# A change to a kernel

A Trainium2 kernel in raw Bass. Each change is traced through the code before it is run; then its result is given, and at the end why.

## The inputs

The reference program's inputs, by name, type and shape:

~~~text
x: float32 [64, 64, 1024]
cond_128: float32 [64, 128]
fside_S_0: float32 [64]
L0_cond_weight: float32 [64, 16, 9]
L0_cond_c_weight: float32 [64, 128]
L0_ffn_kernel: float32 [1024, 1024]
L0_ffn_bias: float32 [1024]
~~~

## The kernel

This version passes the check below.

~~~python
from contextlib import ExitStack
import concourse.bass as bass
from concourse import mybir
ALU = mybir.AluOpType
ACT = mybir.ActivationFunctionType
F32 = mybir.dt.float32
F32R = mybir.dt.float32r
BF16 = mybir.dt.bfloat16
I16 = mybir.dt.int16
AX_X = mybir.AxisListType.X
P = 128
N, C, L = 64, 64, 1024
GROUPS, TAPS, C_DIM = 4, 9, 128
CG = C // GROUPS
Q = P // CG
BLOCKS = L // Q
WIN = BLOCKS + 1
PAD = TAPS // 2
NS = P // CG
TILES = N // NS * GROUPS
F = 1024
HALF = 512
NH = HALF // BLOCKS
JH = HALF // P
TINY = 2.0 ** -126
LAG, LATE, CATCH_UP = 2, 5, (10, 15, 20)
XWIN, XSPLIT, LEVELS, YRING, ORING, RSRING = 4, 3, 6, 6, 6, 8
KB = F // P
K_INT = 4
ACT_K = (0, 1, 4, 5, 6, 7)
DVE_K = (2, 3)
WHOLE = 28
WARM = 2
LAST = TILES - 1
def build(nc, xw, xr, wt, cond_t, cw_t, cond_bias, ker, bias, out):
    with ExitStack() as ctx:
        def sb(name, shape, dt):
            return ctx.enter_context(nc.sbuf_tensor(name, shape, dt))
        def ps(name, shape, dt=F32):
            return ctx.enter_context(nc.psum_tensor(name, shape, dt))
        def sem(name):
            return ctx.enter_context(nc.semaphore(name))
        ident = sb("ident", [P, P], F32)
        ident_b = sb("ident_b", [P, P], BF16)
        ones = sb("ones", [P, P], F32)
        mask = sb("mask", [P, NS], F32)
        mask_q = sb("mask_q", [P, NS], F32)
        same = sb("same", [P, CG], F32)
        same_b = sb("same_b", [P, Q, CG], F32)
        warm = sb("warm", [P, 2], F32)
        select = sb("select", [P, N], F32R)
        w_raw = sb("w_raw", [P, 2, Q, GROUPS, CG], F32)
        w_hi = sb("w_hi", [P, 2, GROUPS, Q, CG], F32R)
        w_lo = sb("w_lo", [P, 2, GROUPS, Q, CG], F32R)
        condt = sb("condt", [C_DIM, N], F32)
        cond2 = sb("cond2", [C_DIM, 2, N], F32)
        cwt = sb("cwt", [C_DIM, C], F32)
        cbias = sb("cbias", [1, C], F32)
        ctx_r = sb("ctx_r", [P, C], F32R)
        ctx2 = sb("ctx2", [P, GROUPS, Q, CG], F32R)
        k_raw = sb("k_raw", [P, KB, Q * P], F32)
        k_max = sb("k_max", [P, KB], F32)
        k_scale = sb("k_scale", [P, KB], F32)
        k_inv = sb("k_inv", [P, KB], F32)
        k_int = sb("k_int", [P, K_INT, Q * P], I16)
        k_scale_b = sb("k_scale_b", [P, F], F32)
        kq = sb("kq", [P, Q, F], BF16)
        b_row = sb("b_row", [P, F], F32)
        b_stat = sb("b_stat", [P, 4], F32)
        b_int = sb("b_int", [P, F], I16)
        bq = sb("bq", [P, F], F32)
        xwin = sb("xwin", [P, XWIN, NS * WIN], F32)
        x_hi = sb("x_hi", [P, XSPLIT, NS, WIN], F32R)
        x_lo = sb("x_lo", [P, XSPLIT, NS, WIN], F32R)
        col_max = sb("col_max", [P, 2, NS, Q], F32)
        inv8 = sb("inv8", [P, 2, NS], F32)
        picked = sb("picked", [P, 2, NS], F32)
        row_scale = sb("row_scale", [P, RSRING], F32)
        a_int = sb("a_int", [P, 2, NS * BLOCKS], I16)
        a_t = sb("a_t", [P, LEVELS, Q, NS, CG], BF16)
        y = sb("y", [P, YRING, F], F32)
        y_max = sb("y_max", [P, 2], F32)
        last_max = sb("last_max", [P, 2], F32)
        y_scale = sb("y_scale", [P, 2], F32)
        y_inv = sb("y_inv", [P, 2], F32)
        y_int = sb("y_int", [P, 2, F], I16)
        o_sb = sb("o_sb", [P, ORING, F], F32)
        conv_ps = ps("conv_ps", [P, 2, 2, HALF])
        dense_ps = ps("dense_ps", [P, 2, HALF])
        small_ps = ps("small_ps", [P, HALF])
        spread_ps = small_ps[:, 0:NS * Q]
        cmax_ps = small_ps[:, NS * Q:NS * Q + NS]
        rmax_ps = small_ps[:, NS * Q + NS:NS * Q + 2 * NS]
        turn_ps = ps("turn_ps", [P, NS, P], I16)
        turn_f32 = turn_ps[:].rearrange("b j p -> b (j p)").bitcast(F32)
        s = {name: sem(name) for name in (
            "cond_in", "b_in", "ones_made", "ident_made", "ident_b_made", "warm_made",
            "mask_made", "mask_q_made", "same_made", "same_b_made", "select_made", "cond_made", "ctx_mm",
            "ctx_rounded", "ctx_made", "w_hi_made", "w_lo_made",
            "k_max_made", "k_scale_made", "k_inv_made", "k_rounded_dve", "k_rounded_act",
            "k_turned", "k_taken", "b_max_made", "b_scale_made", "b_inv_made",
            "b_rounded", "b_made",
            "hi_made", "lo_made", "conv_made", "col_max_made", "col_max_masked",
            "max_spread", "row_max_made", "picked_made", "inv_made", "a_rounded", "a_rounded_dve", "a_turned",
            "a_made", "dense_made0", "dense_made1", "scaled0", "scaled1", "biased0", "biased1", "biased_last", "biased0_pool",
            "y_max_made", "y_scale_made", "y_inv_made", "y_rounded", "y_dequantised", "o_made", "last_max", "last_rounded", "last_made")}
        w_in = [sem(f"w_in{i}") for i in range(2)]
        xwin_in = [sem(f"xwin_in{i}") for i in range(XWIN)]
        k_in = [sem(f"k_in{i}") for i in range(KB // 2)]
        x_in = [sem(f"x_in{i}") for i in range(ORING)]
        stored = [sem(f"stored{i}") for i in range(ORING)]
        def conv_cols(at):
            return conv_ps[:, at].rearrange("p h (n b) -> p (h n) b", b=BLOCKS)
        block = ctx.enter_context(nc.Block())
        def wait(eng, name, value):
            if value > 0:
                eng.wait_ge(s[name] if isinstance(name, str) else name, value)
        def there(t):
            return 0 <= t < TILES
        def half(h):
            return slice(h * HALF, (h + 1) * HALF)
        def second_step(t):
            return t + LATE - sum(t >= t0 for t0 in CATCH_UP)
        def seconds(k):
            return [t for t in range(TILES) if second_step(t) == k]
        def outs(k):
            return [t for t in seconds(k - 2) if t < LAST]
        def pool_adds(t, h):
            return t < LAST and (h == 1 or t > LAST - 3)
        def dense_bank(t, h):
            return conv_ps[:, (LAST + 1) % 2, h, :] if t == LAST - 1 else dense_ps[:, h, :]
        def nth(t, ring):
            return 16 * (t // ring + 1)
        def k_bank(user):
            if user == 2:
                return turn_f32
            return dense_ps[:, 0 if user in (0, 3) else 1, :]
        K_USERS = (0, 1, "scale0", 2, 3, 4, 5, 6, 7, "scale1")
        def k_taken_of(what):
            return K_USERS.index(what) + 1 if what in K_USERS else 0
        @block.sync
        def _(sp):
            def load_k(pair):
                sp.dma_start(k_raw[:, 2 * pair:2 * pair + 2, :],
                             ker[2 * pair:2 * pair + 2].rearrange("f p d -> p f d")
                             ).then_inc(k_in[pair], 16)
            def load_xwin(t):
                wait(sp, "lo_made", t - XWIN + 1)
                sp.dma_start(xwin[:, t % XWIN, :], xw[t]).then_inc(xwin_in[t % XWIN], 16)
            for ch in range(2):
                sp.dma_start(w_raw[:, ch].rearrange("p q g o -> p (q g o)"), wt[ch]
                             ).then_inc(w_in[ch], 16)
            load_xwin(0)
            load_k(0)
            load_k(1)
            load_xwin(1)
            load_xwin(2)
            sp.dma_start(b_row[:], bias.partition_broadcast(P)).then_inc(s["b_in"], 16)
            load_xwin(3)
            load_k(2)
            load_k(3)
            def load_x(t):
                at = t % ORING
                if t >= ORING:
                    sp.wait_ge(stored[at], nth(t - ORING, ORING))
                sp.dma_start(o_sb[:, at, :], xr[t]).then_inc(x_in[at], 16)
            def store(t):
                sp.wait_ge(s["o_made"], t + 1)
                sp.dma_start(out[t], o_sb[:, t % ORING, :]).then_inc(stored[t % ORING], 16)
            def store_last():
                for h in range(2):
                    sp.wait_ge(s["last_made"], h + 1)
                    sp.dma_start(out[LAST][:, half(h)], o_sb[:, LAST % ORING, half(h)]
                                 ).then_inc(stored[LAST % ORING], 16)
            for k in range(1, second_step(LAST) + 3):
                if XWIN <= k + XWIN - 1 < TILES:
                    load_xwin(k + XWIN - 1)
                if there(k - 3):
                    load_x(k - 3)
                for t in outs(k - 1):
                    store(t)
            store_last()
            for at in range(ORING):
                sp.wait_ge(stored[at], nth(LAST - (LAST - at) % ORING, ORING)
                           + 16 * (at == LAST % ORING))
        @block.gpsimd
        def _(pool):
            pool.memset(ones[:], 1.0).then_inc(s["ones_made"], 1)
            pool.wait_ge(s["ones_made"], 1)
            pool.affine_select(out=ident[:], in_=ones[:], compare_op=ALU.is_equal, fill=0.0,
                               base=0, pattern=[[-1, P]], channel_multiplier=1
                               ).then_inc(s["ident_made"], 1)
            def split_w(ch):
                pool.wait_ge(s["w_hi_made"], ch + 1)
                pool.tensor_tensor(w_lo[:, ch], w_raw[:, ch].rearrange("p q g o -> p g q o"),
                                   w_hi[:, ch].bitcast(F32), ALU.subtract
                                   ).then_inc(s["w_lo_made"], 1)
            def split(t):
                wait(pool, "hi_made", t + 1)
                wait(pool, "k_rounded_dve", 2 if t == 1 else 0)
                wait(pool, "conv_made", t - XSPLIT + 1)
                at = t % XSPLIT
                pool.tensor_tensor(x_lo[:, at].rearrange("p n b -> p (n b)"),
                                   xwin[:, t % XWIN, :],
                                   x_hi[:, at].bitcast(F32).rearrange("p n b -> p (n b)"),
                                   ALU.subtract).then_inc(s["lo_made"], 1)
            def add_bias(t, h):
                wait(pool, f"scaled{h}", t + 1)
                wait(pool, "b_made", 1)
                pool.tensor_tensor(y[:, t % YRING, half(h)], y[:, t % YRING, half(h)],
                                   bq[:, half(h)], ALU.add
                                   ).then_inc(s["biased1" if h else "biased0_pool"], 1)
            def add_x(t):
                at = t % ORING
                wait(pool, "y_dequantised", t + 1)
                pool.wait_ge(x_in[at], nth(t, ORING))
                pool.tensor_tensor(o_sb[:, at, :], y[:, t % YRING, :], o_sb[:, at, :], ALU.add
                                   ).then_inc(s["o_made"], 1)
            for ch in range(2):
                split_w(ch)
            for t in range(2):
                split(t)
            for k in range(second_step(LAST) + 2):
                for t in seconds(k - 1):
                    for h in range(2):
                        if pool_adds(t, h):
                            add_bias(t, h)
                if there(k + 2):
                    split(k + 2)
                for t in outs(k):
                    add_x(t)
        @block.scalar
        def _(act):
            act.dma_start(condt[:], cond_t).then_inc(s["cond_in"], 16)
            act.dma_start(cwt[:], cw_t).then_inc(s["cond_in"], 16)
            act.dma_start(cbias[:], cond_bias.unsqueeze(0)).then_inc(s["cond_in"], 16)
            act.wait_ge(s["ones_made"], 1)
            act.activation(warm[:], ones[:, 0:2], ACT.Copy, scale=ones[:, 2:3]
                           ).then_inc(s["warm_made"], 1)
            act.wait_ge(s["ident_made"], 1)
            act.copy(ident_b[:], ident[:]).then_inc(s["ident_b_made"], 1)
            for part in range(2):
                rows = slice(part * N, (part + 1) * N)
                act.copy(select[rows, :], ident[rows, rows]).then_inc(s["select_made"], 1)
            act.wait_ge(s["cond_in"], 48)
            act.copy(cond2[:], condt[:].unsqueeze(1).to_broadcast([C_DIM, 2, N])
                     ).then_inc(s["cond_made"], 1)
            for ch in range(2):
                act.wait_ge(w_in[ch], 16)
                act.copy(w_hi[:, ch], w_raw[:, ch].rearrange("p q g o -> p g q o")
                         ).then_inc(s["w_hi_made"], 1)
            def round_x(t):
                wait(act, xwin_in[t % XWIN], nth(t, XWIN))
                wait(act, "conv_made", t - XSPLIT + 1)
                wait(act, "lo_made", t - XSPLIT + 1)
                act.copy(x_hi[:, t % XSPLIT].rearrange("p n b -> p (n b)"),
                         xwin[:, t % XWIN, :]).then_inc(s["hi_made"], 1)
            def k_round(fb):
                act.wait_ge(s["k_inv_made"], fb // 2 + 1)
                act.activation(k_int[:, fb % K_INT], k_raw[:, fb, :], ACT.Copy,
                               scale=k_inv[:, fb:fb + 1]).then_inc(s["k_rounded_act"], 1)
            def k_take(user):
                act.wait_ge(s["k_turned"], user + 1)
                what = K_USERS[user]
                if what in ("scale0", "scale1"):
                    ins = act.copy(k_scale_b[:, half(int(what[-1]))], k_bank(user))
                else:
                    ins = act.copy(kq[:, :, what * P:(what + 1) * P],
                                   k_bank(user).bitcast(I16).rearrange("b (q f) -> b q f", q=Q))
                ins.then_inc(s["k_taken"], 1)
            def bias_levels():
                act.wait_ge(s["b_inv_made"], 1)
                act.activation(b_int[:], b_row[:], ACT.Copy, scale=b_stat[:, 2:3]
                               ).then_inc(s["b_rounded"], 1)
                act.wait_ge(s["b_rounded"], 1)
                act.activation(bq[:], b_int[:], ACT.Copy, scale=b_stat[:, 1:2]
                               ).then_inc(s["b_made"], 1)
            def take_levels(t):
                wait(act, "a_turned", t + 1)
                wait(act, "dense_made0", t - LEVELS + 1)
                wait(act, "dense_made1", t - LEVELS + 1)
                act.copy(a_t[:, t % LEVELS].rearrange("b q j o -> b j q o"),
                         turn_ps[:].rearrange("b j (q o) -> b j q o", q=Q)
                         ).then_inc(s["a_made"], 1)
            def round_levels(t):
                at = t % 2
                if t < WHOLE:
                    return
                wait(act, "inv_made", t + 1)
                wait(act, "a_turned", t - 1)
                for n in range(NS // 2, NS):
                    ins = act.activation(a_int[:, at, n * BLOCKS:(n + 1) * BLOCKS],
                                         conv_cols(at)[:, n, :], ACT.Copy,
                                         scale=inv8[:, at, n:n + 1])
                ins.then_inc(s["a_rounded"], 1)
            def quantise(t):
                wait(act, "y_inv_made", t + 1)
                wait(act, "y_dequantised", t - 1)
                act.activation(y_int[:, t % 2], y[:, t % YRING, :], ACT.Copy,
                               scale=y_inv[:, t % 2:t % 2 + 1]).then_inc(s["y_rounded"], 1)
                wait(act, "y_rounded", t + 1)
                act.activation(y[:, t % YRING, :], y_int[:, t % 2], ACT.Copy,
                               scale=y_scale[:, t % 2:t % 2 + 1]).then_inc(s["y_dequantised"], 1)
            def quantise_last():
                at = LAST % 2
                wait(act, "y_inv_made", LAST + 1)
                wait(act, "y_dequantised", LAST - 1)
                for h in range(2):
                    act.activation(y_int[:, at, half(h)], y[:, LAST % YRING, half(h)], ACT.Copy,
                                   scale=y_inv[:, at:at + 1]).then_inc(s["last_rounded"], 1)
            round_x(0)
            k_round(0)
            k_round(1)
            round_x(1)
            for user in range(5):
                k_take(user)
            round_x(2)
            take_levels(0)
            round_x(3)
            take_levels(1)
            round_x(4)
            bias_levels()
            take_levels(2)
            round_x(5)
            k_round(4)
            k_round(5)
            k_take(5)
            take_levels(3)
            k_take(6)
            round_x(6)
            k_round(6)
            k_round(7)
            k_take(7)
            take_levels(4)
            k_take(8)
            k_take(9)
            round_x(7)
            for k in range(6, second_step(LAST) + 2):
                if there(k - 1):
                    take_levels(k - 1)
                if there(k + 2):
                    round_x(k + 2)
                for t in outs(k)[:1]:
                    quantise(t)
                if there(k):
                    round_levels(k)
                for t in outs(k)[1:]:
                    quantise(t)
            quantise_last()
        @block.tensor
        def _(pe):
            def warm_up():
                for i in range(WARM):
                    pe.matmul(turn_f32.rearrange("p (i f) -> p i f", f=P), ident[:],
                              ident[:].unsqueeze(1).to_broadcast([P, JH, P]),
                              start=True, stop=True)
            pe.wait_ge(s["ident_made"], 1)
            warm_up()
            pe.wait_ge(s["cond_made"], 1)
            pe.matmul(small_ps[:, 0:C], cond2[:].rearrange("d p n -> d (p n)"), cwt[:],
                      start=True, stop=False)
            pe.matmul(small_ps[:, 0:C], ones[0:1, :], cbias[:], start=False, stop=True
                      ).then_inc(s["ctx_mm"], 1)
            warm_up()
            def terms(t, pairs):
                at, g, x_at = t % 2, t % GROUPS, t % XSPLIT
                for x, w in pairs:
                    if x is x_lo:
                        wait(pe, "lo_made", t + 1)
                    if t == 0 and w is w_lo:
                        pe.wait_ge(s["w_lo_made"], 2)
                    for ch in range(2):
                        for hs in range(2):
                            mm = pe.matmul(
                                conv_ps[:, at, hs, :].rearrange("p (n b) -> p n b", n=NH),
                                w[:, ch, g].rearrange("p q o -> p (q o)"),
                                x[:, x_at, hs * NH:(hs + 1) * NH, ch:ch + BLOCKS],
                                start=False, stop=False, skip_group_check=True)
                return mm
            def conv_start(t):
                at, g, n0 = t % 2, t % GROUPS, t // GROUPS * NS
                wait(pe, "a_rounded_dve", t - 1)
                wait(pe, "a_rounded", t - 1 - WHOLE)
                wait(pe, "hi_made", t + 1)
                for hs in range(2):
                    ns = slice(n0 + hs * NH, n0 + (hs + 1) * NH)
                    pe.matmul(
                        conv_ps[:, at, hs, :].rearrange("p (n b) -> p n b", n=NH),
                        ctx2[:, g].rearrange("k q o -> k (q o)"),
                        select[:, ns].unsqueeze(2).to_broadcast([P, NH, BLOCKS]),
                        start=True, stop=False, skip_group_check=True)
                terms(t, ((x_hi, w_hi),))
            def conv_rest(t):
                terms(t, ((x_hi, w_lo), (x_lo, w_hi))).then_inc(s["conv_made"], 1)
            def conv(t):
                conv_start(t)
                conv_rest(t)
            def spread_max(t):
                wait(pe, "col_max_masked", t + 1)
                if t == 0:
                    pe.wait_ge(s["same_b_made"], 1)
                pe.matmul(spread_ps, same_b[:].rearrange("p q o -> p (q o)"),
                          col_max[:, t % 2].rearrange("p n q -> p (n q)"),
                          start=True, stop=True).then_inc(s["max_spread"], 1)
            def turn_levels(t):
                wait(pe, "a_rounded_dve", t + 1)
                wait(pe, "a_rounded", t + 1 - WHOLE)
                wait(pe, "a_made", t)
                if t == 0:
                    pe.wait_ge(s["k_taken"], k_taken_of("scale0"))
                for j in range(NS):
                    mm = pe.transpose(turn_ps[:, j, :].bitcast(BF16),
                                      a_int[:, t % 2, j * BLOCKS:(j + 1) * BLOCKS].bitcast(BF16),
                                      ident_b[:])
                mm.then_inc(s["a_turned"], 1)
            def dense(t, h):
                wait(pe, "a_made", t + 1)
                if t < LAST - 1:
                    wait(pe, "scaled1" if h else "biased0", t)
                elif t == LAST:
                    wait(pe, f"scaled{h}", t - 1)
                if t == 0:
                    pe.wait_ge(s["k_taken"], len(K_USERS) * (h + 1) // 2)
                for q in range(Q):
                    mm = pe.matmul(dense_bank(t, h),
                                   a_t[:, t % LEVELS, q].rearrange("b j o -> b (j o)"),
                                   kq[:, q, half(h)], start=(q == 0), stop=(q == Q - 1))
                mm.then_inc(s[f"dense_made{h}"], 1)
            def k_turn(user):
                wait(pe, "k_taken", user if user >= 5 else (0, 0, 0, 1, 2)[user])
                what = K_USERS[user]
                if what in ("scale0", "scale1"):
                    h = int(what[-1])
                    pe.wait_ge(s["k_inv_made"], 2 * (h + 1))
                    for j in range(JH):
                        f = h * JH + j
                        mm = pe.matmul(k_bank(user)[:, j * P:(j + 1) * P],
                                       k_scale[:, f:f + 1].to_broadcast([P, P]), ident[:],
                                       start=True, stop=True)
                else:
                    if what in ACT_K:
                        pe.wait_ge(s["k_rounded_act"], ACT_K.index(what) + 1)
                    else:
                        pe.wait_ge(s["k_rounded_dve"], DVE_K.index(what) + 1)
                    for q in range(Q):
                        mm = pe.transpose(
                            k_bank(user).bitcast(BF16)[:, q * P:(q + 1) * P],
                            k_int[:, what % K_INT, q * P:(q + 1) * P].bitcast(BF16), ident_b[:])
                mm.then_inc(s["k_turned"], 1)
            pe.wait_ge(s["ident_b_made"], 1)
            pe.wait_ge(s["select_made"], 2)
            pe.wait_ge(s["ctx_made"], 2)
            def k_turns(first, last):
                for user in range(first, last + 1):
                    k_turn(user)
            conv(0)
            k_turns(0, 2)
            conv_start(1)
            spread_max(0)
            k_turns(3, 4)
            conv_rest(1)
            turn_levels(0)
            conv_start(2)
            spread_max(1)
            conv_rest(2)
            turn_levels(1)
            dense(0, 0)
            conv_start(3)
            spread_max(2)
            conv_rest(3)
            turn_levels(2)
            dense(1, 0)
            conv_start(4)
            spread_max(3)
            conv_rest(4)
            k_turn(5)
            turn_levels(3)
            k_turn(6)
            dense(2, 0)
            conv_start(5)
            spread_max(4)
            conv_rest(5)
            k_turn(7)
            turn_levels(4)
            k_turn(8)
            dense(3, 0)
            k_turn(9)
            spread_max(5)
            dense(0, 1)
            for k in range(6, TILES):
                again = seconds(k)
                conv(k)
                turn_levels(k - 1)
                if len(again) == 2:
                    dense(again[0], 1)
                dense(k - LAG, 0)
                spread_max(k)
                dense(again[-1], 1)
            dense(LAST - 1, 0)
            turn_levels(LAST)
            dense(LAST - 1, 1)
            dense(LAST, 0)
            dense(LAST, 1)
        @block.vector
        def _(dve):
            dve.wait_ge(s["ident_made"], 1)
            dve.tensor_reduce(mask[:], ident[:].rearrange("p (q o) -> p q o", q=Q), AX_X, ALU.add
                              ).then_inc(s["mask_made"], 1)
            dve.tensor_reduce(same[:], ident[:].rearrange("p (q o) -> p o q", q=Q), AX_X, ALU.add
                              ).then_inc(s["same_made"], 1)
            dve.wait_ge(s["mask_made"], 1)
            dve.tensor_scalar(mask_q[:], mask[:], 1.0 / 127, None, ALU.mult
                              ).then_inc(s["mask_q_made"], 1)
            dve.wait_ge(s["same_made"], 1)
            dve.tensor_copy(same_b[:], same[:].unsqueeze(1).to_broadcast([P, Q, CG])
                            ).then_inc(s["same_b_made"], 1)
            dve.wait_ge(s["ctx_mm"], 1)
            dve.tensor_copy(ctx_r[:], small_ps[:, 0:C]).then_inc(s["ctx_rounded"], 1)
            dve.wait_ge(s["ctx_rounded"], 1)
            dve.tensor_copy(ctx2[0:N], ctx_r[0:N].bitcast(F32).rearrange("k (g o) -> k g o", g=GROUPS)
                            .unsqueeze(2).to_broadcast([N, GROUPS, Q, CG])
                            ).then_inc(s["ctx_made"], 1)
            dve.tensor_tensor(
                ctx2[N:P],
                small_ps[N:P, 0:C].rearrange("k (g o) -> k g o", g=GROUPS)
                .unsqueeze(2).to_broadcast([N, GROUPS, Q, CG]),
                ctx_r[N:P].bitcast(F32).rearrange("k (g o) -> k g o", g=GROUPS)
                .unsqueeze(2).to_broadcast([N, GROUPS, Q, CG]), ALU.subtract
                ).then_inc(s["ctx_made"], 1)
            def k_levels(pair):
                fs = slice(2 * pair, 2 * pair + 2)
                dve.wait_ge(k_in[pair], 16)
                dve.tensor_reduce(k_max[:, fs], k_raw[:, fs, :], AX_X, ALU.max,
                                  apply_absolute_value=True).then_inc(s["k_max_made"], 1)
                dve.wait_ge(s["k_max_made"], pair + 1)
                for fb in (2 * pair, 2 * pair + 1):
                    dve.tensor_scalar(k_scale[:, fb:fb + 1], k_max[:, fb:fb + 1], 1.0 / 127, TINY,
                                      ALU.mult, ALU.max).then_inc(s["k_scale_made"], 1)
                dve.wait_ge(s["k_scale_made"], 2 * pair + 2)
                dve.reciprocal(k_inv[:, fs], k_scale[:, fs]).then_inc(s["k_inv_made"], 1)
                dve.wait_ge(s["k_inv_made"], pair + 1)
                for fb in (2 * pair, 2 * pair + 1):
                    if fb in DVE_K:
                        wait(dve, "k_taken", k_taken_of(fb - K_INT))
                        dve.tensor_scalar(k_int[:, fb % K_INT], k_raw[:, fb, :],
                                          k_inv[:, fb:fb + 1], None, ALU.mult
                                          ).then_inc(s["k_rounded_dve"], 1)
            def bias_scale():
                dve.wait_ge(s["b_in"], 16)
                dve.tensor_reduce(b_stat[:, 0:1], b_row[:], AX_X, ALU.max,
                                  apply_absolute_value=True).then_inc(s["b_max_made"], 1)
                dve.wait_ge(s["b_max_made"], 1)
                dve.tensor_scalar(b_stat[:, 1:2], b_stat[:, 0:1], 1.0 / 32767, TINY, ALU.mult,
                                  ALU.max).then_inc(s["b_scale_made"], 1)
                dve.wait_ge(s["b_scale_made"], 1)
                dve.reciprocal(b_stat[:, 2:3], b_stat[:, 1:2]).then_inc(s["b_inv_made"], 1)
            def scale_half(t, h):
                wait(dve, f"dense_made{h}", t + 1)
                if pool_adds(t, h):
                    wait(dve, "o_made", t - YRING + 1)
                    to = y[:, t % YRING, half(h)]
                else:
                    to = dense_bank(t, h)
                dve.scalar_tensor_tensor(out=to, in0=dense_bank(t, h),
                                         scalar=row_scale[:, t % RSRING:t % RSRING + 1],
                                         in1=k_scale_b[:, half(h)],
                                         op0=ALU.mult, op1=ALU.mult).then_inc(s[f"scaled{h}"], 1)
            def add_bias(t, h):
                wait(dve, f"scaled{h}", t + 1)
                wait(dve, "b_made", 1)
                wait(dve, "o_made", t - YRING + 1)
                dve.tensor_tensor(y[:, t % YRING, half(h)], dense_ps[:, h, :], bq[:, half(h)],
                                  ALU.add).then_inc(s["biased_last" if h else "biased0"], 1)
            def column_max(t):
                wait(dve, "conv_made", t + 1)
                dve.tensor_reduce(cmax_ps,
                                  conv_ps[:, t % 2].rearrange("p h (n b) -> p (h n) b", b=BLOCKS),
                                  AX_X, ALU.max, apply_absolute_value=True
                                  ).then_inc(s["col_max_made"], 1)
                wait(dve, "col_max_made", t + 1)
                wait(dve, "max_spread", t - 1)
                if t == 0:
                    dve.wait_ge(s["mask_q_made"], 1)
                dve.scalar_tensor_tensor(out=col_max[:, t % 2],
                                         in0=cmax_ps.unsqueeze(2).to_broadcast([P, NS, Q]),
                                         scalar=127 * TINY,
                                         in1=mask_q[:].unsqueeze(1).to_broadcast([P, NS, Q]),
                                         op0=ALU.max, op1=ALU.mult
                                         ).then_inc(s["col_max_masked"], 1)
            def levels(t):
                at, r_at = t % 2, t % RSRING
                wait(dve, "max_spread", t + 1)
                dve.tensor_reduce(rmax_ps, spread_ps.rearrange("p (n q) -> p n q", q=Q),
                                  AX_X, ALU.max).then_inc(s["row_max_made"], 1)
                wait(dve, "row_max_made", t + 1)
                dve.reciprocal(inv8[:, at], rmax_ps).then_inc(s["inv_made"], 1)
                wait(dve, "scaled1", t - RSRING + 1)
                dve.tensor_tensor_reduce(out=picked[:, at], in0=rmax_ps, in1=mask[:],
                                         scale=1.0, scalar=0.0, op0=ALU.mult, op1=ALU.add,
                                         accum_out=row_scale[:, r_at:r_at + 1]
                                         ).then_inc(s["picked_made"], 1)
                wait(dve, "inv_made", t + 1)
                wait(dve, "a_turned", t - 1)
                mine = NS if t < WHOLE else NS // 2
                dve.tensor_tensor(a_int[:, at, 0:mine * BLOCKS]
                                  .rearrange("p (n b) -> p n b", b=BLOCKS),
                                  conv_cols(at)[:, 0:mine, :],
                                  inv8[:, at, 0:mine].unsqueeze(2)
                                  .to_broadcast([P, mine, BLOCKS]), ALU.mult
                                  ).then_inc(s["a_rounded_dve"], 1)
            def scale_of(t):
                at = slice(t % 2, t % 2 + 1)
                wait(dve, "y_max_made", t + 1)
                wait(dve, "y_dequantised", t - 1)
                dve.tensor_scalar(y_scale[:, at], y_max[:, at], 1.0 / 127, TINY, ALU.mult,
                                  ALU.max).then_inc(s["y_scale_made"], 1)
                wait(dve, "y_scale_made", t + 1)
                dve.reciprocal(y_inv[:, at], y_scale[:, at]).then_inc(s["y_inv_made"], 1)
            def out_scale(t):
                at = slice(t % 2, t % 2 + 1)
                if pool_adds(t, 0):
                    wait(dve, "biased0_pool", t - LAST + 3)
                else:
                    wait(dve, "biased0", t + 1)
                wait(dve, "biased1", t + 1)
                dve.tensor_reduce(y_max[:, at], y[:, t % YRING, :], AX_X, ALU.max,
                                  apply_absolute_value=True).then_inc(s["y_max_made"], 1)
                scale_of(t)
            def add_x_last():
                at, o_at = LAST % 2, LAST % ORING
                dve.wait_ge(x_in[o_at], nth(LAST, ORING))
                for h in range(2):
                    dve.wait_ge(s["last_rounded"], h + 1)
                    dve.scalar_tensor_tensor(out=o_sb[:, o_at, half(h)], in0=y_int[:, at, half(h)],
                                             scalar=y_scale[:, at:at + 1],
                                             in1=o_sb[:, o_at, half(h)],
                                             op0=ALU.mult, op1=ALU.add
                                             ).then_inc(s["last_made"], 1)
            def maximum_last(h):
                wait(dve, "biased_last" if h else "biased0", 1 if h else LAST - 1)
                dve.tensor_reduce(last_max[:, h:h + 1], y[:, LAST % YRING, half(h)], AX_X, ALU.max,
                                  apply_absolute_value=True).then_inc(s["last_max"], 1)
            def out_scale_last():
                at = slice(LAST % 2, LAST % 2 + 1)
                dve.wait_ge(s["last_max"], 2)
                dve.tensor_reduce(y_max[:, at], last_max[:], AX_X, ALU.max
                                  ).then_inc(s["y_max_made"], 1)
                scale_of(LAST)
            k_levels(0)
            k_levels(1)
            column_max(0)
            bias_scale()
            levels(0)
            column_max(1)
            levels(1)
            column_max(2)
            scale_half(0, 0)
            levels(2)
            add_bias(0, 0)
            column_max(3)
            k_levels(2)
            scale_half(1, 0)
            levels(3)
            add_bias(1, 0)
            column_max(4)
            k_levels(3)
            scale_half(2, 0)
            levels(4)
            add_bias(2, 0)
            for k in range(5, TILES):
                again = seconds(k)
                column_max(k)
                if len(again) == 2:
                    scale_half(again[0], 1)
                for t in outs(k):
                    out_scale(t)
                scale_half(k - LAG, 0)
                levels(k)
                if not pool_adds(k - LAG, 0):
                    add_bias(k - LAG, 0)
                scale_half(again[-1], 1)
            out_scale(LAST - 3)
            scale_half(LAST - 1, 0)
            scale_half(LAST - 1, 1)
            out_scale(LAST - 2)
            scale_half(LAST, 0)
            add_bias(LAST, 0)
            maximum_last(0)
            out_scale(LAST - 1)
            scale_half(LAST, 1)
            add_bias(LAST, 1)
            maximum_last(1)
            out_scale_last()
            add_x_last()
def kernel(x, cond_128, fside_S_0, L0_cond_weight, L0_cond_c_weight, L0_ffn_kernel, L0_ffn_bias):
    import numpy as np
    import concourse.bacc as bacc
    from concourse.bass_utils import run_bass_kernel_spmd
    x = np.asarray(x).reshape(N // NS, NS, GROUPS, CG, L)
    padded = np.pad(x, ((0, 0),) * 4 + ((PAD, PAD),))
    windows = padded.reshape(N // NS, NS, GROUPS, CG, WIN, Q)[..., ::-1].transpose(0, 2, 5, 3, 1, 4)
    taps = np.asarray(L0_cond_weight).reshape(GROUPS, CG, CG, TAPS)[..., ::-1].transpose(2, 3, 0, 1)
    taps = np.pad(taps.reshape(CG, TAPS, C), ((0, 0), (Q - 1, Q - 1), (0, 0)))
    toeplitz = np.stack([np.stack([taps[:, Q * (1 - ch) + u:Q * (1 - ch) + u + Q]
                                   for u in range(Q)]) for ch in range(2)])
    turned = np.asarray(L0_ffn_kernel).reshape(P, Q, KB, P).transpose(2, 3, 1, 0)
    arrays = {
        "x_windows": windows.reshape(TILES, P, NS * WIN),
        "x_rows": x.transpose(0, 2, 1, 3, 4).reshape(TILES, P, L),
        "taps": toeplitz.reshape(2, P, Q * C),
        "cond_t": np.asarray(cond_128).T,
        "c_weight_t": np.asarray(L0_cond_c_weight).T,
        "cond_bias": np.asarray(fside_S_0),
        "ffn_kernel": turned.reshape(KB, P, Q * P),
        "ffn_bias": np.asarray(L0_ffn_bias),
    }
    arrays = {k: np.ascontiguousarray(v) for k, v in arrays.items()}
    nc = bacc.Bacc("TRN2", target_bir_lowering=False, num_devices=1)
    args = [nc.dram_tensor(k, v.shape, mybir.dt.from_np(v.dtype), kind="ExternalInput").ap()
            for k, v in arrays.items()]
    out = nc.dram_tensor("out", (TILES, P, F), F32, kind="ExternalOutput").ap()
    build(nc, *args, out)
    got = run_bass_kernel_spmd(nc, [arrays], core_ids=[0]).results[0]["out"]
    return np.ascontiguousarray(got.reshape(N // NS, GROUPS, NS, CG, F).transpose(0, 2, 1, 3, 4)
                                ).reshape(N, C, F)
~~~

## The check

Each version is built for the chip and then run in the instruction-level simulator with its race detector on. The run must end, and the outputs must be finite and agree with the reference within bounds. A version can fail by a data race, a semaphore race, a deadlock, NaN or inf, wrong values, a read of memory that it has not written, or a refusal by the build. The simulator fills memory that was never written with NaN and refuses most reads of bytes that still belong to an earlier tile.

## Change 1, to the kernel above

~~~diff
--- before.py
+++ after.py
@@ -102,7 +102,7 @@
             "b_rounded", "b_made",
             "hi_made", "lo_made", "conv_made", "col_max_made", "col_max_masked",
             "max_spread", "row_max_made", "picked_made", "inv_made", "a_rounded", "a_rounded_dve", "a_turned",
-            "a_made", "dense_made0", "dense_made1", "scaled0", "scaled1", "biased0", "biased1", "biased_last", "biased0_pool",
+            "a_made", "dense_made0", "dense_made1", "scaled0", "scaled1", "biased0", "biased1", "biased_last",
             "y_max_made", "y_scale_made", "y_inv_made", "y_rounded", "y_dequantised", "o_made", "last_max", "last_rounded", "last_made")}
         w_in = [sem(f"w_in{i}") for i in range(2)]
         xwin_in = [sem(f"xwin_in{i}") for i in range(XWIN)]
@@ -124,9 +124,9 @@
         def seconds(k):
             return [t for t in range(TILES) if second_step(t) == k]
         def outs(k):
-            return [t for t in seconds(k - 2) if t < LAST]
+            return [t for t in seconds(k - 1) if t < LAST]
         def pool_adds(t, h):
-            return t < LAST and (h == 1 or t > LAST - 3)
+            return h == 1 and t < LAST - 1
         def dense_bank(t, h):
             return conv_ps[:, (LAST + 1) % 2, h, :] if t == LAST - 1 else dense_ps[:, h, :]
         def nth(t, ring):
@@ -209,7 +209,7 @@
                 wait(pool, "b_made", 1)
                 pool.tensor_tensor(y[:, t % YRING, half(h)], y[:, t % YRING, half(h)],
                                    bq[:, half(h)], ALU.add
-                                   ).then_inc(s["biased1" if h else "biased0_pool"], 1)
+                                   ).then_inc(s["biased1"], 1)
             def add_x(t):
                 at = t % ORING
                 wait(pool, "y_dequantised", t + 1)
@@ -418,7 +418,7 @@
                 if t < LAST - 1:
                     wait(pe, "scaled1" if h else "biased0", t)
                 elif t == LAST:
-                    wait(pe, f"scaled{h}", t - 1)
+                    wait(pe, "scaled1" if h else "biased0", t - 1)
                 if t == 0:
                     pe.wait_ge(s["k_taken"], len(K_USERS) * (h + 1) // 2)
                 for q in range(Q):
@@ -618,11 +618,11 @@
                 dve.reciprocal(y_inv[:, at], y_scale[:, at]).then_inc(s["y_inv_made"], 1)
             def out_scale(t):
                 at = slice(t % 2, t % 2 + 1)
-                if pool_adds(t, 0):
-                    wait(dve, "biased0_pool", t - LAST + 3)
+                wait(dve, "biased0", t + 1)
+                if pool_adds(t, 1):
+                    wait(dve, "biased1", t + 1)
                 else:
-                    wait(dve, "biased0", t + 1)
-                wait(dve, "biased1", t + 1)
+                    wait(dve, "biased_last", t - LAST + 2)
                 dve.tensor_reduce(y_max[:, at], y[:, t % YRING, :], AX_X, ALU.max,
                                   apply_absolute_value=True).then_inc(s["y_max_made"], 1)
                 scale_of(t)
@@ -637,7 +637,7 @@
                                              op0=ALU.mult, op1=ALU.add
                                              ).then_inc(s["last_made"], 1)
             def maximum_last(h):
-                wait(dve, "biased_last" if h else "biased0", 1 if h else LAST - 1)
+                wait(dve, "biased_last" if h else "biased0", 2 if h else TILES)
                 dve.tensor_reduce(last_max[:, h:h + 1], y[:, LAST % YRING, half(h)], AX_X, ALU.max,
                                   apply_absolute_value=True).then_inc(s["last_max"], 1)
             def out_scale_last():
@@ -676,12 +676,11 @@
                     out_scale(t)
                 scale_half(k - LAG, 0)
                 levels(k)
-                if not pool_adds(k - LAG, 0):
-                    add_bias(k - LAG, 0)
+                add_bias(k - LAG, 0)
                 scale_half(again[-1], 1)
-            out_scale(LAST - 3)
-            scale_half(LAST - 1, 0)
-            scale_half(LAST - 1, 1)
+            for h in range(2):
+                scale_half(LAST - 1, h)
+                add_bias(LAST - 1, h)
             out_scale(LAST - 2)
             scale_half(LAST, 0)
             add_bias(LAST, 0)
~~~

### Trace

1. The diff, in order.
 - Semaphore list: `biased0_pool` goes.
 - `outs(k)` becomes `seconds(k - 1)`, so store, `add_x`, `quantise` and `out_scale` shift one step earlier.
 - `pool_adds` becomes `h == 1 and t < LAST - 1`. Half 0 of tiles 29 and 30, and half 1 of tile 30, leave Pool.
 - Pool `add_bias` increments `biased1` only.
 - `dense(LAST, 0)` waits on `biased0` instead of `scaled0`.
 - `out_scale` waits on `biased0`, plus `biased1` or `biased_last`.
 - `maximum_last` waits for 2 and `TILES`.
 - DVE loop: `add_bias(k - LAG, 0)` is unconditional.
 - DVE tail: `out_scale(LAST - 3)` goes, and `scale_half` plus `add_bias` for tile 30 run over both halves.

2. Constants: TILES = 32, LAST = 31, NS = 8, Q = 8, YRING = ORING = 6. `second_step(t)` is t+5 up to 9, t+4 for 10..14, t+3 for 15..19 and t+2 from 20. So `seconds(14)` = [9, 10], `seconds(18)` = [14, 15], `seconds(22)` = [19, 20]; `seconds(31)` = [29] and `seconds(32)` = [30].

3. Does the earlier `outs` drop or repeat a tile? In the DVE loop k = 5..31, `outs(5)` is empty, `outs(6)` = [0], `outs(15)` = [9, 10] and `outs(31)` = `seconds(30)` = [28]. The removed `out_scale(LAST - 3)` was tile 28, now covered inside the loop; tiles 29 and 30 follow in the tail. ACT runs k = 6..34, with `outs(6)` = [0] and `outs(33)` = [30]. Pool runs to 34. Sync stores `outs(k - 1)` for k up to 35, with tile 30 at k = 34. Each tile is handled once.

4. Does the earlier step close a cycle? At Pool step k the order is `add_bias(t, 1)` for `seconds(k-1)`, `split(k + 2)`, `add_x(t)` for the same t. `add_x` waits on `y_dequantised`, from ACT step k, which waits on `y_inv_made`, from DVE step k. DVE step k needs `conv_made` k+1, whose `lo_made` k+1 came from Pool step k-2. Its `biased1` t+1 comes from the Pool `add_bias` earlier in that step, fed by `scale_half(again[-1], 1)` in DVE step k-1. ACT runs `round_x(k + 2)` before `quantise`, so `split(k + 2)` is not blocked. For k = 6: t = 0, all producers lie at steps 5 or 6. For k = 15: `out_scale(10)` needs `y_dequantised` 9, tiles 0..8, from earlier steps. No cycle is found.

5. Ring of `y`. DVE `add_bias(t, 0)` at step t+2 waits `o_made` t-5, that is `add_x` of tile t-6, at Pool step `second_step(t-6)+1`, at most t. The wait orders the reuse and is reachable. `o_sb` reuse stays under `stored`: `load_x(k - 3)` waits for the store of tile k-9, issued by sync step k-2 at the latest.

6. Counts of `biased0`: tiles 0, 1, 2 before the loop, then k = 5..31 gives tiles 3..29. After the loop it stands at 30, the tail's `add_bias(30, 0)` makes 31, and `add_bias(31, 0)` makes 32. `maximum_last(0)` waits 32. `biased_last` gets tile 30 and then tile 31; `out_scale(30)` waits 30 - 31 + 2 = 1 and `maximum_last(1)` waits 2. `biased1` gets tiles 0..29, and `out_scale(29)` waits 30. All are reachable. No use of `biased0_pool` remains.

7. Where do the scaled values of tile 30 lie? `dense_bank(30, h)` is `conv_ps[:, 32 % 2, h, :]` = `conv_ps[:, 0, h, :]`. `pool_adds(30, h)` is false for both halves, so `scale_half(30, h)` takes `to = dense_bank(t, h)` and scales in place in conv_ps bank (0, h). Before the change, half 0 and half 1 of tile 30 went to `y` and Pool added the bias there.

8. What does the new `add_bias(LAST - 1, h)` read? The DVE function, untouched by the diff, says `dve.tensor_tensor(y[:, t % YRING, half(h)], dense_ps[:, h, :], bq[:, half(h)], ALU.add)`. It names `dense_ps`, not `dense_bank(t, h)`. For tiles up to 29 and for 31 the two are the same bank; for tile 30 they are not. So tile 30's scaled product is never read, and `y[:, 0, half(h)]` receives whatever lies in `dense_ps[:, h, :]`.

9. Is that read ordered against PE? PE's tail is `dense(30, 0)`, `turn_levels(31)`, `dense(30, 1)`, `dense(31, 0)`, `dense(31, 1)`. `dense(31, 0)` writes `dense_ps[:, 0, :]` and waits `biased0` at t - 1 = 30. That value is reached by `add_bias(29, 0)` in DVE step 31, before `add_bias(30, 0)` raises it to 31. Its other wait, `a_made` 32, comes from ACT after `turn_levels(31)`, and says nothing of the DVE tail. In the other direction, `add_bias(30, 0)` waits only `scaled0` 31 (its own `scale_half(30, 0)`, behind `dense_made0` 31), `b_made` and `o_made` 25. None of these implies that `dense(31, 0)` has finished: it would be `dense_made0` 32. So the DVE read and the PE write of the same bank have no order either way.

10. Half 1: `dense(31, 1)` writes `dense_ps[:, 1, :]` and waits `scaled1` 30, raised by `scale_half(29, 1)`. `add_bias(30, 1)` reads that bank after `scaled1` 31 only. PE's own order and `dense_made1` 31 (`dense(30, 1)`) place it before `dense(31, 1)` at best on PE, with no link from the DVE read. This is a second unordered pair. The Trainium skill's PSUM page states that a TensorE write and a VectorE access to one bank and quadrant at once raise a collision, and must be guarded per bank.

11. Does any other earlier fault precede it? `conv_ps` slot 0 is reused by `dense(30, 0)` after `turn_levels(30)` inside the loop, which waited `a_rounded_dve` 31 and `a_rounded` 3; that covers all reads of tile 30's convolution. The new add takes one PSUM and one SBUF input and writes fp32 SBUF, legal on VectorE. The build meets no new shape or space.

12. Weighing: the missing order in steps 9 and 10 exists on every schedule. Wrong values are the companion fault: tile 30 takes the scaled data of tile 29, or tile 31's raw sums, in place of its own (half 1 may find older sums, since tile 29's half 1 went to `y`). With the detector on during the run, the unordered accesses come before any comparison of outputs. The forecast is a data race on `dense_ps` between DVE `add_bias(30, h)` and PE `dense(31, h)`.

Verdict before the run: it fails with a data race (chance of passing: 3 in 100).

### Result

The version failed with a data race.

~~~text
PsumBankConflict: PSUM bank conflict (core 0): PE WRITE(dense_ps) and the earlier DVE READ(dense_ps) both use PSUM bank 4, partitions 0-31, and nothing orders them: the earlier instruction is DVE instruction #431 and engine PE is only synchronized with DVE instructions through #428.
Prior Instruction I-3665 : DVE TensorTensor wait:S[o_made]>=25 out=[dt.float32@y_set:[[6144, 128], [1, 512]]] in=[dt.float32@dense_ps_set:[[1024, 128], [1, 512]], dt.float32@bq_set:[[1024, 128], [1, 512]]] op=AluOpType.add  update:S[biased0]++1
Current Instruction I-2663 :  PE Matmult wait:S[biased0]>=30 out=[dt.float32@dense_ps_set:[[1024, 128], [1, 512]]] in=[dt.bfloat16@kq_set:[[8192, 128], [1, 512]], dt.bfloat16@a_t_set+1024:[[6144, 128], [1, 128]]] start_tensor_calc=True stop_tensor_calc=False tile_size=(128, 128) tile_position=(0, 0) 
~~~

## Trying a fix

Steps 8 and 9 found it. The DVE read with o_made>=25 that updates biased0 is add_bias(30, 0); the PE write with biased0>=30 opens dense(31, 0). Both name dense_ps, bank 4. The read must use dense_bank, which also cures step 10's half 1.

~~~diff
--- before.py
+++ after.py
@@ -570,5 +570,5 @@
                 wait(dve, "b_made", 1)
                 wait(dve, "o_made", t - YRING + 1)
-                dve.tensor_tensor(y[:, t % YRING, half(h)], dense_ps[:, h, :], bq[:, half(h)],
+                dve.tensor_tensor(y[:, t % YRING, half(h)], dense_bank(t, h), bq[:, half(h)],
                                   ALU.add).then_inc(s["biased_last" if h else "biased0"], 1)
             def column_max(t):
~~~

Tile 30's adds now read conv_ps slot 0, where scale_half(30, h) left its product. The last dense_ps users before dense(31, h) are then add_bias(29, 0) and scale_half(29, 1), counted by biased0 30 and scaled1 30, exactly what PE awaits. No count changes, and no later matmul writes that conv_ps slot. The remaining risk is a fault hidden in the earlier outs steps; the ring waits recounted there look reachable. Chance of passing: 93 in 100.

The patched version passed the check.

The run confirms that the pair in the message is gone and outputs agree (the patched version was not run on a chip). The patch cures the fault and gives up no part of the change. The forecast's "no later matmul writes that conv_ps slot" is too wide: `dense(30, 1)` can follow `add_bias(30, 0)`, but it writes the other half's bank. "Must use `dense_bank`" is also too strong: naming tile 30's `conv_ps` bank would do.

## Why change 1 failed

Two engines must be kept apart per PSUM bank and quadrant, as the PSUM page of the Trainium skill states. The `add_bias` line stood unchanged in the passing kernel: `pool_adds(30, h)` was true there, so `scale_half` sent tile 30 to `y`, Pool added the bias, and DVE's `add_bias` never ran for that tile. On a chip. By the code a chip (not run) would also give wrong values for tile 30 in any order; an overlap could raise a collision.

The trace in hindsight. The forecast before the first run was right. Step 8 decided it by setting `dense_ps[:, h, :]` against `dense_bank(30, h)`, and step 9 found the reported pair.

Step 4 is false at "all producers lie at steps 5 or 6": for tile 0, `biased0` 1 comes from `add_bias(0, 0)` before the DVE loop. At k = 15 its `scale_half(again[-1], 1)` feeds only tile 10; tile 9 is fed by `scale_half(again[0], 1)`. The cycle argument still holds. Step 10's "`scaled1` 31 only" leaves out the waits on `b_made` and `o_made` 25; neither orders the read against `dense(31, 1)`.

The failing run settles that the half 0 pair is unordered. The half 1 pair of step 10 and the wrong values of step 12 are not shown by the message, though the code supports both. The pass of the patched version also shows that the earlier `outs` and the new counts of steps 3 to 6 meet no deadlock in the simulator.

To carry over. When a change routes a tile with a special bank through a helper that it used to bypass, check that each helper reads the bank its producer wrote, then what orders that read before the next write of the bank.
